# A change to a kernel

A Trainium2 kernel in raw Bass. Each change is traced through the code before it is run; then its result is given, and at the end why.

## The inputs

From the reference program:

~~~python
kernel_name = 'mk_decoder_postln_d1_seqx_r8_305cf8'
~~~

The reference program's inputs, by name, type and shape:

~~~text
x: float32 [2, 512, 128]
ctx_1024: float32 [2, 154, 128]
L0_attn_Wq: float32 [128, 128]
L0_attn_Wk: float32 [128, 128]
L0_attn_Wv: float32 [128, 128]
L0_attn_Wo: float32 [128, 128]
L0_attn_bo: float32 [128]
L0_xattn_Wq: float32 [128, 128]
L0_xattn_bq: float32 [128]
L0_xattn_Wk: float32 [128, 128]
L0_xattn_bk: float32 [128]
L0_xattn_Wv: float32 [128, 128]
L0_xattn_bv: float32 [128]
L0_xattn_Wo: float32 [128, 128]
L0_xattn_bo: float32 [128]
L0_ffn_gate_w: float32 [15, 128]
L0_ffn_fc1_w: float32 [15, 256, 128]
L0_ffn_fc1_b: float32 [15, 256]
L0_ffn_geglu_mult: float32 [15, 128]
L0_ffn_fc2_w: float32 [15, 128, 128]
L0_ffn_fc2_b: float32 [15, 128]
L0_ffn_s_fc1_w: float32 [512, 128]
L0_ffn_s_fc1_b: float32 [512]
L0_ffn_s_geglu_mult: float32 [256]
L0_ffn_s_fc2_w: float32 [128, 256]
L0_ffn_s_fc2_b: float32 [128]
~~~

## The kernel

This version passes the check below. Parts that the changes do not touch are left out, as marked.

~~~python
from contextlib import ExitStack
import concourse.bass as bass
from concourse import mybir
F32 = mybir.dt.float32
F32R = mybir.dt.float32r
BF16 = mybir.dt.bfloat16
ALU = mybir.AluOpType
ACT = mybir.ActivationFunctionType
AX = mybir.AxisListType
P = 128
D = 128
B, N = 2, 512
NT = B * N // P
TPB = N // P
H, DH = 16, 8
NS = 154
C2 = NS - P
QA = N - NS
QB0 = QA - 2 * P
QB = P - QB0
G = 4
E = 15
U = 17
LNEPS = 1e-5
EPS = 1e-6
NEG = -1e10
PAD = -3e38
# ... lines 28 to 38 stand in the diff
        def sb(name, shape, dt=F32):
            return ctx.enter_context(nc.sbuf_tensor(name, shape, dt))
        def sem(name):
            return ctx.enter_context(nc.semaphore(name))
        bank = [ctx.enter_context(nc.psum_tensor(f"bank{i}", [P, 512], F32)) for i in range(8)]
# ... lines 44 to 49 left out
        maskS = sb("maskS", [P, P], BF16)
        maskT = sb("maskT", [P, P], BF16)
# ... lines 52 to 58 stand in the diff
        wqs_sb = sb("wqs_sb", [P, G, P])
        wks_sb = sb("wks_sb", [P, G, P])
        bqk_sb = sb("bqk_sb", [P, 2, G])
        wv_sb = sb("wv_sb", [P, D])
# ... lines 63 to 82 stand in the diff
        mv = sb("mv", [P, NT, 2])
        lnv = sb("lnv", [P, NT])
        rstd = sb("rstd", [P, NT])
        x1 = sb("x1", [P, NT, D])
        x1b = osb[:].rearrange("p i t d -> p (i t) d")
        epsc = sb("epsc", [P, 1])
        vx = sb("vx", [P, B, 2, D])
        va = sb("va", [P, B, 2, H, 32])
# ... lines 91 to 97 left out
        hisk = sb("hisk", [P, G, B * NS], F32R)
        hisq = hisk
# ... lines 100 to 102 left out
        mA = sb("mA", [P, B, H])
        mB = sb("mB", [P, B, H])
        mmA = sb("mmA", [P, G, P])
# ... lines 106 to 114 stand in the diff
        rstd2 = sb("rstd2", [P, NT])
        y2 = x_sb
        x2 = xb
        x2hi = sb("x2hi", [P, B, N], F32R)
        x2lo = sb("x2lo", [P, B, N], F32R)
        ghi = sb("ghi", [P, 16], F32R)
        glo = sb("glo", [P, 16], F32R)
        LG = E + 5
        lg = sb("lg", [P, NT, LG])
        top = sb("top", [P, NT, 8])
        vals = sb("vals", [P, NT, 8])
        rep = sb("rep", [P, NT, LG])
        sel = sb("sel", [P, NT, E])
        dl = sb("dl", [P, NT, E])
        el = sb("el", [P, NT, E])
        em = sb("em", [P, NT, E])
        zs = sb("zs", [P, NT])
        s3 = sb("s3", [P, NT])
        dn = sb("dn", [P, NT])
        rd = sb("rd", [P, NT])
# ... lines 135 to 145 stand in the diff
        a = eq
        yT = qT
        st3 = sb("st3", [P, NT, 6])
# ... lines 149 to 157 stand in the diff
                 "kst_mm kst_full kst_his ks_ready qst_mm qst_full qst_his qs_ready x1T_mm x1T_ready "
                 "s_mm m_ready mhi_ready mlo_ready mt_mm sT_mm p_ready pv_mm oraw_ready db_mm rdx_ready "
# ... lines 160 to 166 stand in the diff
        block = ctx.enter_context(nc.Block())
        PAIRS = [(2, 3), (6, 7), (0, 1), (4, 5)]
        POS = {t: 2 * i + j for i, pr in enumerate(PAIRS) for j, t in enumerate(pr)}
# ... lines 170 to 174 left out
        X2BANK = [1, 7]
        LGBANK = [0, 6]
# ... lines 177 to 194 stand in the diff
                after.setdefault(n, []).append(step)
            return after
# ... lines 197 to 206 stand in the diff
        def slot(k):
            return k // G, k % G
        @block.sync
        def _(sp):
            sp.dma_start(wA_sb[:], wA).then_inc(S["ld_wA"], 16)
            sp.dma_start(ctx_sb[:], ctxT).then_inc(S["ld_ctx"], 16)
            sp.dma_start(wv_sb[:], wv).then_inc(S["ld_wv"], 16)
            sp.dma_start(wks_sb[:], wks).then_inc(S["ld_wks"], 16)
            sp.dma_start(bqk_sb[:, 0, :], bqs).then_inc(S["ld_bias"], 16)
            sp.dma_start(bqk_sb[:, 1, :], bks).then_inc(S["ld_bias"], 16)
            for i, v in enumerate((boA, bv, boX)):
                sp.dma_start(bo_bc[:, i, :], v.partition_broadcast(P)).then_inc(S["ld_bias"], 16)
            sp.dma_start(x_sb[:], x.rearrange("b (k p) d -> p (b k) d", p=P)).then_inc(S["ld_x"], 16)
            sp.dma_start(wqs_sb[:], wqs).then_inc(S["ld_wqs"], 16)
            sp.dma_start(wo_sb[:], wo).then_inc(S["ld_wo"], 16)
            sp.dma_start(wop_sb[:], wop).then_inc(S["ld_wop"], 16)
            sp.dma_start(gate_sb[:, 0:E], gateT).then_inc(S["ld_gate"], 16)
# ... lines 224 to 231 stand in the diff
            for s in range(B):
                if s:
# ... lines 234 to 247 stand in the diff
                sp.dma_start(out.rearrange("b (k p) d -> p (b k) d", p=P)[:, t:t + 2, :],
                             res[:, 2 * i:2 * i + 2, :]).then_inc(S["stored"], 16)
            sp.wait_ge(S["stored"], 64)
        @block.tensor
        def _(pe):
            mm = nc.tensor.matmul
            pe.wait_ge(S["ld_wA"], 16)
            pe.wait_ge(S["ld_xT0"], 16)
            for t in range(NT):
                if t == TPB:
                    pe.wait_ge(S["ld_xT1"], 16)
# ... lines 259 to 262 left out
            for b in range(B):
                mm(bank[4 + b][:], wA_sb[:, 0:D], xT_sb[:, b * N:(b + 1) * N], start=True, stop=True).then_inc(S["q_mm"], 1)
# ... lines 265 to 356 left out
            def scores(n):
                b, c = n // 8, CHUNKS[n % 8]
                bk = bank[sbank(n)]
# ... lines 360 to 389 left out
            def scores_T(n):
                b, c = divmod(n, 8)
                bk = bank[2 + n % 2]
# ... lines 393 to 412 left out
            def pv(b, u):
# ... lines 414 to 418 left out
                for w in range(G):
                    k = G * u + w
                    mm(o[32 * w:32 * w + 32, :], va[:, b, 0, k, :], pT1[:, b, k, :], start=(u % 2 == 0), stop=False,
                       skip_group_check=True, tile_position=(0, 32 * w))
                for w in range(G):
                    k = G * u + w
                    r = mm(o[32 * w:32 * w + 32, P:NS], va[0:C2, b, 1, k, :], pT2[0:C2, b, k, :], start=False, stop=True,
                           skip_group_check=True, tile_position=(0, 32 * w))
# ... lines 427 to 435 left out
            def wo_x(b):
# ... lines 437 to 457 left out
            def router(s):
# ... lines 459 to 470 left out
            def comb_transposes(s):
# ... lines 472 to 498 left out
            for c in range(8):
# ... lines 500 to 502 left out
                if c == XC:
                    comb_transposes(0)
# ... lines 505 to 508 left out
                if c == XJ:
                    wo_x(0)
                if c >= 3 and c % 2:
# ... lines 512 to 536 stand in the diff
            def gated_bias(s):
                pe.wait_ge(S["cT_ready"], s + 1)
                pe.wait_ge(S["ld_small"], 48)
                mm(bank[OUTBANK[s]][:], b2_sb[:], combT[:, s, :], start=False, stop=False, skip_group_check=True)
            def y_transposes(s):
                for k in range(TPB):
                    if k % 2 == 0:
# ... lines 544 to 558 stand in the diff
            pe.wait_ge(S["c_ident16"], 2)
            residual(0)
            gated_bias(0)
# ... lines 562 to 570 stand in the diff
            pool.memset(vsb[:, :, P:P + 1], 1.0).then_inc(S["c_misc"], 1)
            pool.memset(mcol[:], 1.0 / NS).then_inc(S["c_misc"], 1)
            pool.memset(epsc[:], LNEPS).then_inc(S["c_misc"], 1)
            pool.memset(headmask[:], 1.0).then_inc(S["c_headmask"], 1)
            pool.memset(ident[:], 0.0).then_inc(S["c_zero"], 1)
            pool.wait_ge(S["c_headmask"], 1)
            hm = headmask[:].rearrange("p (h d) -> p h d", d=DH)
            pool.affine_select(out=hm, in_=hm, compare_op=ALU.is_ge, fill=0.0, base=0,
                               pattern=[[-DH, H], [0, DH]], channel_multiplier=1).then_inc(S["c_headmask"], 1)
            pool.wait_ge(S["c_headmask"], 2)
            pool.affine_select(out=hm, in_=hm, compare_op=ALU.is_ge, fill=0.0, base=DH - 1,
                               pattern=[[DH, H], [0, DH]], channel_multiplier=-1).then_inc(S["c_headmask"], 1)
            pool.wait_ge(S["c_zero"], 1)
            pool.affine_select(out=ident[:], in_=ident[:], compare_op=ALU.not_equal, fill=1.0, base=0,
                               pattern=[[-1, P]], channel_multiplier=1).then_inc(S["c_ident"], 1)
            pool.memset(mv_t2[:], 0.0).then_inc(S["c_mvt0"], 1)
            pool.wait_ge(S["ld_x"], 16)
# ... lines 588 to 598 left out
            pool.wait_ge(S["c_selD0"], 1)
            sd = selD[:].rearrange("p (w c) -> p w c", c=32)
            pool.affine_select(out=sd, in_=sd, compare_op=ALU.not_equal, fill=1.0, base=-DH,
                               pattern=[[-32, G], [0, 32]], channel_multiplier=1).then_inc(S["c_selD"], 1)
            pool.memset(mmA[:], 0.0).then_inc(S["c_mm0"], 1)
            pool.memset(mmB[:], 0.0).then_inc(S["c_mm0"], 1)
            pool.memset(va[:], 0.0).then_inc(S["c_va0"], 1)
            pool.wait_ge(S["c_va0"], 1)
            pool.memset(va[:, :, :, :, DH:DH + 1], 1.0).then_inc(S["va_ready"], 1)
            pool.wait_ge(S["vx_ready"], 2)
            for b in range(B):
                for c, n in enumerate((P, C2)):
                    pool.tensor_copy(va[0:n, b, c, :, 0:DH].rearrange("p (v g) d -> p v g d", v=G),
                                     vx[0:n, b, c, :].rearrange("p (g v d) -> p v g d", g=G, v=G))                        .then_inc(S["va_ready"], 1)
            for g in range(G):
                pool.wait_ge(S["kst_full"], g + 1)
                pool.wait_ge(S["lomask_ready"], 2)
# ... lines 616 to 626 stand in the diff
                pool.tensor_tensor(y2[:, t, :], x1[:, t, :], cb[:, t // TPB, :], ALU.add).then_inc(S["y2a_ready"], 1)
# ... lines 628 to 659 stand in the diff
            for i in range(4):
                dve.wait_ge(S["ek_done"], i + 1)
# ... lines 662 to 664 left out
                dve.scalar_tensor_tensor(out=ksb[:, 2 * i:2 * i + 2, :],
                                         in0=bank[i][:].rearrange("p (t n) -> p t n", t=2)[:, :, 0:P], scalar=0.0,
                                         in1=ek[:, i, :, :], op0=ALU.max, op1=add_).then_inc(S["k_ready"], 1)
            for b in range(B):
                dve.wait_ge(S["eq_done"], b + 1)
                dve.tensor_scalar(eq[:, b, :], eq[:, b, :], 1.0, None, ALU.min).then_inc(S["eqmin_done"], 1)
                dve.wait_ge(S["eqmin_done"], b + 1)
                dve.scalar_tensor_tensor(out=qT[:, b, :], in0=bank[4 + b][:], scalar=0.0, in1=eq[:, b, :],
                                         op0=ALU.max, op1=add_).then_inc(S["q_ready"], 1)
            dve.wait_ge(S["c_headmask"], 3)
            for b in range(B):
                dve.wait_ge(S["kvs_mm"], b + 1)
# ... lines 677 to 684 left out
            dve.tensor_reduce(lomask[:, 0:1], hw[:, :, 2:4, 0], AX.XY, add_).then_inc(S["lomask_ready"], 1)
            dve.tensor_reduce(lomask[:, 1:2], hw[:, :, 1, 0], AX.X, add_).then_inc(S["lomask_ready"], 1)
# ... lines 687 to 730 left out
            dve.tensor_copy(ident16[:], ident[:]).then_inc(S["c_ident16"], 1)
            dve.tensor_copy(maskS[:], maskf[:, 0, :]).then_inc(S["c_mask16"], 1)
            dve.tensor_copy(maskT[:], maskf[:, 1, :]).then_inc(S["c_mask16"], 1)
# ... lines 734 to 742 left out
            def maxima(n):
                b, c = n // 8, CHUNKS[n % 8]
                bk = bank[sbank(n)]
# ... lines 746 to 749 left out
            def maxima_split(b, part):
                if part:
                    dve.wait_ge(S["mt_mm"], b + 1)
                    for hf in range(2):
                        q = qs[:, 2 * hf:2 * hf + 2, b * NS:(b + 1) * NS]
                        dve.tensor_tensor(q, bank[6 + hf][:, 0:2 * NS].rearrange("p (g n) -> p g n", g=2), q.bitcast(F32), add_)\
                            .then_inc(S["qm_ready"], 1)
                    return
                dve.wait_ge(S["m_ready"], 16 * (b + 1))
                dve.wait_ge(S["c_mm0"], 2)
                if b:
                    dve.wait_ge(S["mt_mm"], 1)
                views = [(t[0:r].rearrange("p g (v c) -> p g v c", v=G), m[0:r, b, :].rearrange("p (v g) -> p g v", v=G))
                         for t, m, r in ((mmA, mA, P), (mmB, mB, QB))]
                for to, m in views:
                    dve.tensor_scalar(to[:, :, :, 3 * DH].bitcast(F32R), m, -1.0, None, mul_).then_inc(S["mhi_ready"], 1)
                for n, (to, m) in enumerate(views):
                    dve.wait_ge(S["mhi_ready"], 2 * b + n + 1)
                    dve.scalar_tensor_tensor(out=to[:, :, :, 3 * DH + 1], in0=m, scalar=-1.0, in1=to[:, :, :, 3 * DH],
                                             op0=mul_, op1=sub_).then_inc(S["mlo_ready"], 1)
            def second_norm(tiles, n0):
                stats(lambda t: y2[:, t, :], st2, mv2, tiles, n0, "st2_done", "mv2_ready")
# ... lines 772 to 789 stand in the diff
                    dve.wait_ge(S["rdx_ready"], 2 * b + hf + 1)
                    dve.tensor_tensor(on[:, b, 2 * hf:2 * hf + 2, QB0:2 * P], oraw[:, b, 2 * hf:2 * hf + 2, :],
                                      rdx[:, b, 2 * hf:2 * hf + 2, :], mul_).then_inc(S["on_ready"], 1)
            def attended(b, apply_=True):
                dve.wait_ge(S["wox_mm"], b + 1)
                dve.wait_ge(S["x1b_ready"], 2 * b + 2)
                t = b * TPB + 2
                dve.tensor_tensor(y2[:, t:t + 2, :], bank[WOXBANK[b]][:, 0:2 * P].rearrange("p (t d) -> p t d", t=2), x1b[:, t:t + 2, :], add_)                    .then_inc(S["y2_ready"], 1)
                dve.wait_ge(S["y2_ready"], b + 1)
                second_norm((t, t + 1), 4 + 2 * b)
                if apply_:
                    second_apply((t, t + 1), 2 + b)
            def x2_split(b):
                dve.wait_ge(S["x2hi_ready"], b + 1)
                dve.tensor_tensor(x2lo[:, b, :], bank[X2BANK[b]][:], x2hi[:, b, :].bitcast(F32), sub_).then_inc(S["x2lo_ready"], 1)
            def gates_logits(b):
                T = slice(b * TPB, (b + 1) * TPB)
                dve.wait_ge(S["lg_mm"], b + 1)
                dve.wait_ge(S["c_lg0"], 2)
                dve.tensor_copy(lg[:, T, 0:E], bank[LGBANK[b]][:, 0:TPB * 16].rearrange("p (t e) -> p t e", e=16)[:, :, 0:E])                    .then_inc(S["lg_ready"], 1)
            def gates(b):
                T = slice(b * TPB, (b + 1) * TPB)
                dve.wait_ge(S["lg_ready"], b + 1)
                for t in range(b * TPB, (b + 1) * TPB):
                    dve.max(top[:, t, :], lg[:, t, 0:E]).then_inc(S["top_ready"], 1)
                dve.wait_ge(S["top_ready"], TPB * (b + 1))
                dve.tensor_copy(vals[:, T, 0:3], top[:, T, 0:3]).then_inc(S["vals_ready"], 1)
                dve.tensor_tensor(dl[:, T, :], lg[:, T, 0:E], top[:, T, 0:1].broadcast_to([P, TPB, E]), sub_).then_inc(S["dl_ready"], 1)
                dve.wait_ge(S["vals_ready"], b + 1)
                for t in range(b * TPB, (b + 1) * TPB):
                    dve.match_replace(rep[:, t, :], vals[:, t, :], lg[:, t, :], PAD).then_inc(S["rep_ready"], 1)
                dve.wait_ge(S["rep_ready"], TPB * (b + 1))
                dve.tensor_tensor(sel[:, T, :], rep[:, T, 0:E], lg[:, T, 0:E], ALU.not_equal).then_inc(S["sel_ready"], 1)
                dve.wait_ge(S["el_ready"], b + 1)
                dve.wait_ge(S["sel_ready"], b + 1)
                dve.tensor_tensor(em[:, T, :], el[:, T, :], sel[:, T, :], mul_).then_inc(S["em_ready"], 1)
                dve.tensor_reduce(zs[:, T], el[:, T, :], AX.X, add_).then_inc(S["zs_ready"], 1)
                dve.wait_ge(S["em_ready"], b + 1)
                dve.tensor_reduce(s3[:, T], em[:, T, :], AX.X, add_).then_inc(S["s3_ready"], 1)
                dve.wait_ge(S["s3_ready"], b + 1)
                dve.wait_ge(S["zs_ready"], b + 1)
                dve.scalar_tensor_tensor(out=dn[:, T], in0=zs[:, T], scalar=1e-20, in1=s3[:, T], op0=mul_, op1=add_)                    .then_inc(S["dn_ready"], 1)
                dve.wait_ge(S["dn_ready"], b + 1)
                dve.reciprocal(rd[:, T], dn[:, T]).then_inc(S["rd_ready"], 1)
                dve.wait_ge(S["rd_ready"], b + 1)
                dve.wait_ge(S["c_comb0"], 1)
                dve.tensor_tensor(comb[:, T, 0:E], em[:, T, :], rd[:, T].unsqueeze(2).broadcast_to([P, TPB, E]), mul_)                    .then_inc(S["comb_ready"], 1)
            for n in range(8):
                maxima(n)
                if n == 4:
# ... lines 840 to 843 left out
                    dve.tensor_tensor(glo[:], gate_sb[:], ghi[:].bitcast(F32), sub_).then_inc(S["g_lo"], 1)
                    dve.tensor_copy(identr[:], ident[:]).then_inc(S["c_ident16"], 1)
# ... lines 846 to 849 left out
            for n in range(9, 16):
                maxima(n)
                if n == XN:
                    dve.wait_ge(S["y2a_ready"], 4)
                    second_norm((0, 1, 4, 5), 0)
                if n == XN + 1:
                    second_apply((0, 1, 4, 5), 1)
            maxima_split(1, 0)
            if XD == 0:
                x2_split(0)
            maxima_split(1, 1)
# ... lines 861 to 873 stand in the diff
            attended(0, apply_=False)
            if XK < 17:
                second_apply((2, 3), 2)
# ... lines 877 to 913 stand in the diff
                src = lambda t: bank[6 + t // TPB][:, (t % TPB) * P:(t % TPB + 1) * P]
                stats(src, st3, mv3, T, 4 * b, "st3_done", "mv3_ready")
            def third_apply(b):
                T = range(b * TPB, (b + 1) * TPB)
# ... lines 918 to 931 stand in the diff
        @block.scalar
        def _(act):
            def A(out, in_, f, **kw):
                return nc.scalar.activation(out, in_, f, **kw)
            for b in range(B):
                act.dma_start(xT_sb[:, b * N:(b + 1) * N], xT[:, b * N:(b + 1) * N]).then_inc(S[f"ld_xT{b}"], 16)
            act.preload_act_table_set("natural_log_exp_and_others")
            for i in range(4):
                o = bank[i][:].rearrange("p (t n) -> p t n", t=2)
                act.wait_ge(S["kv_mm"], i + 1)
                A(ek[:, i, :, :], o[:, :, 0:P], ACT.Exp).then_inc(S["ek_done"], 1)
                A(vsb[:, 2 * i:2 * i + 2, 0:P], o[:, :, P:2 * P], ACT.Copy).then_inc(S["v_ready"], 1)
            for b in range(B):
                act.wait_ge(S["q_mm"], b + 1)
                A(eq[:, b, :], bank[4 + b][:], ACT.Exp).then_inc(S["eq_done"], 1)
            def rsqrt(mv_view, ln_view, rs_view, n, names):
                act.wait_ge(S["c_misc"], 3)
# ... lines 949 to 970 left out
            for b in range(B):
                act.wait_ge(S["x1T_mm"], b + 1)
                A(x1T[:, b, :], bank[4 + b][:, QB0:2 * P], ACT.Copy).then_inc(S["x1T_ready"], 1)
            act.wait_ge(S["mv_ready"], 8)
            rsqrt(var_of(mv, 0), tiles_of(lnv, 0), tiles_of(rstd, 0), 2, ("lnv_done", "rstd_ready"))
            act.wait_ge(S["lomask_ready"], 2)
            for g in range(G):
                act.wait_ge(S["qst_full"], g + 1)
                A(hisq[:, g, :], fullq[:, g, :], ACT.Copy, scale=lomask[:, 0:1]).then_inc(S["qst_his"], 1)
            def probabilities(n):
                b, c = divmod(n, 8)
                bk = bank[2 + n % 2]
                act.wait_ge(S["sT_mm"], n + 1)
                A(pT1[:, b, 2 * c:2 * c + 2, :], bk[:, 0:2 * NS].rearrange("p (h n) -> p h n", h=2), ACT.Exp).then_inc(S["p_ready"], 1)
# ... lines 985 to 990 stand in the diff
                act.wait_ge(S["mv2_ready"], 6 + 2 * b)
                rsqrt(mv2[:, t, 1], lnv2[:, t], rstd2[:, t], 2 + b, ("lnv2_done", "rstd2_ready"))
            def x2_hi(b):
                act.wait_ge(S["x2T_mm"], b + 1)
                A(x2hi[:, b, :], bank[X2BANK[b]][:], ACT.Copy).then_inc(S["x2hi_ready"], 1)
            def gate_exp(b):
                T = slice(b * TPB, (b + 1) * TPB)
                act.wait_ge(S["dl_ready"], b + 1)
                A(el[:, T, :], dl[:, T, :], ACT.Exp).then_inc(S["el_ready"], 1)
            def comb_copy(s):
                act.wait_ge(S["cT_mm"], s + 1)
                A(combT[:, s, :], bank[CBANK[s]][0:16, :], ACT.Copy).then_inc(S["cT_ready"], 1)
            def den_inverse(b):
                for hf in range(2):
# ... lines 1005 to 1007 left out
                    A(rdx[:, b, 2 * hf:2 * hf + 2, :], bank[6 + hf][:, 0:2 * NS].rearrange("p (u n) -> p u n", u=2), ACT.Ln)\
                        .then_inc(S["rln_ready"], 1)
                for hf in range(2):
# ... lines 1011 to 1021 stand in the diff
                    act.wait_ge(S["mv2_ready"], 4)
                    rsqrt(var_of(mv2, 0), tiles_of(lnv2, 0), tiles_of(rstd2, 0), 1, ("lnv2_done", "rstd2_ready"))
                if n == XF:
                    x2_hi(0)
                if n == XG:
                    gate_exp(0)
                if n == XH:
# ... lines 1029 to 1040 stand in the diff
                    den_inverse(0)
                if n == XK:
                    attended_rsqrt(0)
            o_copy(1, 0)
            o_copy(1, 1)
            if XK == 16:
                attended_rsqrt(0)
# ... lines 1048 to 1072 stand in the diff
                act.preload_act_table_set("gelu_and_others")
            def yT_copy():
                act.wait_ge(S["fc2_mm"], U)
                A(yT[:, 0, :], bank[OUTBANK[0]][:], ACT.Copy).then_inc(S["yT0_ready"], 1)
            def third_rsqrt(b):
                t = slice(b * TPB, (b + 1) * TPB)
                act.wait_ge(S["mv3_ready"], 4 * b + 4)
                rsqrt(mv3[:, t, 1], lnv3[:, t], rstd3[:, t], b + 1, ("lnv3_done", "rstd3_ready"))
# ... lines 1081 to 1095 stand in the diff
                A(yT[:, 1, hf], bank[OUTBANK[1]][:, hf], ACT.Copy).then_inc(S["yT1_ready"], 1)
            third_rsqrt(1)
def kernel(**inputs):
# ... lines 1099 to 1101 left out
    I = {k: np.asarray(v) for k, v in inputs.items()}
    c = np.ascontiguousarray
    def stacked(w, last):
# ... lines 1105 to 1141 left out
    comb_dram = nc.dram_tensor("comb_d", (E, B, N), F32, kind="Internal").ap()
    out = nc.dram_tensor("out_d", (B, N, D), F32, kind="ExternalOutput").ap()
    build(nc, comb_dram=comb_dram, out=out, **args)
    r = run(nc, [{n + "_d": v for n, v in arrays.items()}], core_ids=[0])
    return r.results[0]["out_d"]
~~~

## The check

Each version is built for the chip and then run in the instruction-level simulator with its race detector on. The run must end, and the outputs must be finite and agree with the reference within bounds. A version can fail by a data race, a semaphore race, a deadlock, NaN or inf, wrong values, a read of memory that it has not written, or a refusal by the build. The simulator fills memory that was never written with NaN and refuses most reads of bytes that still belong to an earlier tile.

## Change 1, to the kernel above

~~~diff
--- before.py
+++ after.py
@@ -28,11 +28,12 @@
 SCALE = DH ** -0.5
 UPL = 4
 R = 4
-WSPLIT = P
 HK = [0,3,6,1,2,3,6,2,3,6]
 XA, XB, XC, XD, XE, XF, XG, XH, XI, XJ, XK, XL, XM, XN = 6, 11, 6, 1, 0, 6, 11, 14, 1, 7, 16, 6, 5, 11
 LAG = 3
-assert QB == C2 and QB0 + QB == P and U == 1 + UPL * 4
+SHARED = U - E
+WA = 12
+assert QB == C2 and QB0 + QB == P
 def build(nc, x, xT, ctxT, wA, boA, wqs, wks, bqs, bks, wv, bv, wo, wop, boX, gateT, w1T, b1, mult,
           w2T, b2, comb_dram, out):
     with ExitStack() as ctx:
@@ -52,7 +53,9 @@
         lomask = sb("lomask", [P, 2])
         mcol = sb("mcol", [P, 1])
         x_sb = sb("x_sb", [P, NT, D])
-        xT_sb = sb("xT_sb", [P, NT * P])
+        early = sb("early", [P, U * 2 * P + 48])
+        late = sb("late", [P, U * D])
+        xT_sb = early[:, 0:1024]
         wA_sb = sb("wA_sb", [P, 4 * D])
         ctx_sb = sb("ctx_sb", [P, B * NS])
         bo_bc = sb("bo_bc", [P, 3, D])
@@ -63,20 +66,20 @@
         wo_sb = sb("wo_sb", [P, D])
         wop_sb = sb("wop_sb", [P, G, D])
         gate_sb = sb("gate_sb", [P, 16])
-        w1_sb = sb("w1_sb", [P, U, 2 * P])
+        w1_sb = early[:, 0:U * 2 * P].rearrange("p (u n) -> p u n", u=U)
         b1_sb = sb("b1_sb", [P, U, 2])
         mult_sb = sb("mult_sb", [P, U])
-        w2_sb = sb("w2_sb", [P, U, D])
+        w2_sb = late[:].rearrange("p (u n) -> p u n", u=U)
         b2_sb = sb("b2_sb", [16, D])
         ek = sb("ek", [P, 4, 2, P])
-        ksb = sb("ksb", [P, NT, P])
-        vsb = sb("vsb", [P, NT, P + 1])
-        eq = sb("eq", [P, B, N])
-        qT = sb("qT", [P, B, N])
-        bd = sb("bd", [P, B, P + H])
+        ksb = early[:, 1024:2048].rearrange("p (t n) -> p t n", t=NT)
+        vsb = early[:, 2048:3080].rearrange("p (t n) -> p t n", t=NT)
+        eq = late[:, 0:1024].rearrange("p (b n) -> p b n", b=B)
+        qT = late[:, 1024:2048].rearrange("p (b n) -> p b n", b=B)
+        bd = early[:, 4104:4392].rearrange("p (b n) -> p b n", b=B)
         rden = sb("rden", [P, 4, 2, H])
         osb = sb("osb", [P, 4, 2, P])
-        oT = sb("oT", [P, 2, 4, P])
+        oT = early[:, 3080:4104].rearrange("p (h c n) -> p h c n", h=2, c=4)
         xb = sb("xb", [P, NT, D])
         y = sb("y", [P, NT, D])
         st = sb("st", [P, NT, 6])
@@ -106,9 +109,9 @@
         mmB = sb("mmB", [P, G, P])
         pT1 = sb("pT1", [P, B, H, NS])
         pT2 = sb("pT2", [P, B, H, C2])
-        oraw = sb("oraw", [P, B, G, NS])
+        oraw = early[:, 2048:2048 + B * G * NS].rearrange("p (b g n) -> p b g n", b=B, g=G)
         rdx = fullk[:].rearrange("p g (b n) -> p (g b n)", b=B).rearrange("p (b g n) -> p b g n", b=B, g=G)
-        on = sb("on", [P, B, G, 2 * P])
+        on = early[:, 0:2048].rearrange("p (b g n) -> p b g n", b=B, g=G)
         st2 = sb("st2", [P, NT, 6])
         mv2 = sb("mv2", [P, NT, 2])
         lnv2 = sb("lnv2", [P, NT])
@@ -135,11 +138,10 @@
         comb = sb("comb", [P, NT, 16])
         combT = sb("combT", [16, B, N])
         comb_bc = pT1[:].rearrange("p b h n -> p (b h n)")[:, 0:B * UPL * N].rearrange("p (s j n) -> p s j n", s=B, j=UPL)
-        w1hi = sb("w1hi", [P, R, 2 * P], F32R)
-        w1lo = hisk[:].rearrange("p g n -> p (g n)")[:, 0:R * 2 * P].rearrange("p (r n) -> p r n", r=R)
-        w2hi = sb("w2hi", [P, R, D], F32R)
-        w2lo = sb("w2lo", [P, R, D], F32R)
-        b1g = sb("b1g", [P, R])
+        w1hi = sb("w1hi", [P, U, 2 * P], F32R)
+        w1lo = sb("w1lo", [P, U, 2 * P], F32R)
+        w2hi = sb("w2hi", [P, U, D], F32R)
+        w2lo = sb("w2lo", [P, U, D], F32R)
         ahi = stacks[:].rearrange("p a g n -> p (a g n)")[:, 0:R * N].rearrange("p (r n) -> p r n", r=R)
         alo = sb("alo", [P, R, N], F32R)
         gl = ek[:].rearrange("p i t n -> p (i t n)").rearrange("p (s n) -> p s n", s=2)
@@ -149,9 +151,9 @@
         mv3 = sb("mv3", [P, NT, 2])
         lnv3 = sb("lnv3", [P, NT])
         rstd3 = sb("rstd3", [P, NT])
-        res = ksb
-        names = ("ld_xT0 ld_xT1 ld_wA ld_x ld_ctx ld_wks ld_wqs ld_bias ld_wv ld_wo ld_wop ld_gate ld_w1 ld_w2 ld_small "
-                 "b1g_ready c_mm0 c_mvt0 c_on0 c_gate0 c_lg0 c_comb0 c_selD0 lomask_ready y2a_ready yT0_ready yT1_ready c_ident c_ident16 c_headmask qm_ready rln_ready c_selD c_maskf c_mask16 c_misc c_va0 c_zero "
+        res = y
+        names = ("ld_xT0 ld_xT1 ld_wA ld_x ld_ctx ld_wks ld_wqs ld_bias ld_wv ld_wo ld_wop ld_gate ld_w1a ld_w1b ld_w2 ld_small "
+                 "c_mm0 c_mvt0 c_on0 c_gate0 c_lg0 c_comb0 c_selD0 lomask_ready y2a_ready yT0_ready yT1_ready c_ident c_ident16 c_headmask qm_ready rln_ready c_selD c_maskf c_mask16 c_misc c_va0 c_zero "
                  "kv_mm q_mm ek_done ekmin_done k_ready v_ready eq_done eqmin_done q_ready kvs_mm bd_ready bdk_ready "
                  "num_mm den_ready rden_ready o_ready oT_mm oT_ready wo_mm xb_ready y_ready st_done mv_ready lnv_done "
                  "rstd_ready x1_ready x1b_ready vx_mm vx_ready va_ready mean_mm mean_ready mvbc_ready cb_mm cb_ready "
@@ -160,7 +162,7 @@
                  "on_ready wox_mm y2_ready st2_done mv2_ready lnv2_done rstd2_ready x2_ready x2T_mm x2hi_ready x2lo_ready "
                  "g_hi g_lo lg_mm lg_ready top_ready vals_ready rep_ready sel_ready dl_ready el_ready em_ready zs_ready s3_ready dn_ready "
                  "rd_ready comb_ready cT_mm cT_ready comb_stored0 comb_stored1 "
-                 "w1hi_ready w1lo_ready w1glo_ready w2hi_ready w2lo_ready g_mm h_mm gelu_done gc_ready a_ready ahi_ready alo_ready fc2_mm "
+                 "w2m_ready w1hi_ready w1lo_ready w2hi_ready w2lo_ready g_mm h_mm gelu_done gc_ready a_ready ahi_ready alo_ready fc2_mm "
                  "yT_ready yt_mm y3_ready st3_done mv3_ready lnv3_done rstd3_ready res_ready stored").split()
         S = {n: sem(n) for n in names}
         slot_filled = [[sem(f"slot_filled{s}{j}") for j in range(UPL)] for s in range(B)]
@@ -177,18 +179,12 @@
         CBANK = [0, 7]
         WOXBANK = [1, 5]
         OUTBANK = [4, 5]
-        WALK = [(0, 7, False), (7, 15, True), (15, 22, False), (22, 30, True), (30, 2 * U, False)]
-        def walk(engine, item, after={}):
-            for n0, n1, loop in WALK:
-                if not loop:
-                    for n in range(n0, n1):
-                        item(n, n // U, n % U, n)
-                        for step in after.get(n, ()):
-                            step()
-                else:
-                    with engine.Fori(0, (n1 - n0) // UPL) as i:
-                        for j in range(UPL):
-                            item(UPL * i + (n0 + j), n0 // U, UPL * i + (n0 + j - U * (n0 // U)), n0 + j)
+        def after_item(n, after):
+            for step in after.get(n, ()):
+                step()
+        def gated(n):
+            s, u = divmod(n, U)
+            return s * E + u - SHARED + 1
         def hooks(*steps):
             after = {}
             for n, step in steps:
@@ -197,10 +193,6 @@
         def PE_AFTER(wo_x, attended_x2, router, comb_transposes, y_transposes):
             return hooks((HK[0], lambda: wo_x(1)), (HK[1], attended_x2), (HK[2], lambda: router(1)),
                          (15, lambda: comb_transposes(1)), (20, lambda: y_transposes(0)))
-        def back(n, s, u, k):
-            if isinstance(n, int):
-                return n - k, (n - k) // U, (n - k) % U
-            return n - k, s, u - k
         CHUNKS = [0, 2, 4, 6, 1, 3, 5, 7]
         def sbank(n):
             return n % 4 if n < 8 else n % 2
@@ -224,8 +216,13 @@
             sp.dma_start(b1_sb[:], b1).then_inc(S["ld_small"], 16)
             sp.dma_start(mult_sb[:], mult).then_inc(S["ld_small"], 16)
             sp.dma_start(b2_sb[:], b2).then_inc(S["ld_small"], 16)
-            sp.dma_start(w1_sb[:], w1T).then_inc(S["ld_w1"], 16)
+            sp.wait_ge(S["q_mm"], 2)
+            sp.wait_ge(S["kvs_mm"], 2)
+            sp.dma_start(w1_sb[:, 0:WA, :], w1T[:, 0:WA, :]).then_inc(S["ld_w1a"], 16)
+            sp.wait_ge(S["num_mm"], 4)
             sp.dma_start(w2_sb[:], w2T).then_inc(S["ld_w2"], 16)
+            sp.wait_ge(S["wo_mm"], 2)
+            sp.dma_start(w1_sb[:, WA:U, :], w1T[:, WA:U, :]).then_inc(S["ld_w1b"], 16)
             sp.wait_ge(S["cT_ready"], 1)
             sp.dma_start(comb_dram[:, 0, :], combT[0:E, 0, :]).then_inc(S["comb_stored0"], 16)
             sp.wait_ge(S["pv_mm"], 8)
@@ -234,14 +231,11 @@
                     sp.wait_ge(S["cT_ready"], 2)
                     sp.dma_start(comb_dram[:, 1, :], combT[0:E, 1, :]).then_inc(S["comb_stored1"], 16)
                 sp.wait_ge(S[f"comb_stored{s}"], 16)
-                for j in range(1, UPL):
-                    sp.dma_start(comb_bc[:, s, j, :], comb_dram[j - 1, s, :].partition_broadcast(P))\
-                        .then_inc(slot_filled[s][j], 16)
-                with sp.Fori(0, (U - 1) // UPL - 1) as i:
-                    for j in range(UPL):
-                        sp.wait_ge(S["gc_ready"], UPL * i + (j + 2 + U * s))
-                        sp.dma_start(comb_bc[:, s, j, :], comb_dram[bass.ds(UPL * i + (UPL + j - 1), 1), s, :].partition_broadcast(P))\
-                            .then_inc(slot_filled[s][j], 16)
+                for e in range(E):
+                    j = e % UPL
+                    if e >= UPL:
+                        sp.wait_ge(S["gc_ready"], s * E + e - UPL + 1)
+                    sp.dma_start(comb_bc[:, s, j, :], comb_dram[e, s, :].partition_broadcast(P)).then_inc(slot_filled[s][j], 16)
             for i in range(4):
                 sp.wait_ge(S["res_ready"], 2 * (i + 1))
                 t = ORDER2[2 * i]
@@ -512,25 +506,27 @@
                     pv(1, (c - 3) // 2)
             pv(1, 3)
             den_bc(1)
-            def fc1(n, s, r):
-                pe.wait_ge(S["w1hi_ready"], n + 1)
-                pe.wait_ge(S["w1lo_ready"], n + 1)
-                pe.wait_ge(S["w1glo_ready"], n + 1)
+            def fc1(n):
+                s, u = divmod(n, U)
+                if s == 0:
+                    pe.wait_ge(S["w1lo_ready"], u + 1)
                 for part, (c, signal) in enumerate(((slice(P, 2 * P), "g_mm"), (slice(0, P), "h_mm"))):
-                    bk = bank[2 * part + r % 2]
-                    if r >= 2:
+                    bk = bank[2 * part + n % 2]
+                    if n >= 2:
                         pe.wait_ge(S["gelu_done" if part == 0 else "a_ready"], n - 1)
-                    mm(bk[:], w1hi[:, r % R, c], x2hi[:, s, :], start=True, stop=False)
-                    mm(bk[:], w1hi[:, r % R, c], x2lo[:, s, :], start=False, stop=False)
-                    mm(bk[:], w1lo[:, r % R, c], x2hi[:, s, :], start=False, stop=True).then_inc(S[signal], 1)
-            def fc2(n, s, r, last=False):
-                pe.wait_ge(S["w2lo_ready"], n + 1)
+                    mm(bk[:], w1hi[:, u, c], x2hi[:, s, :], start=True, stop=False)
+                    mm(bk[:], w1hi[:, u, c], x2lo[:, s, :], start=False, stop=False)
+                    mm(bk[:], w1lo[:, u, c], x2hi[:, s, :], start=False, stop=True).then_inc(S[signal], 1)
+            def fc2(n):
+                s, u = divmod(n, U)
+                if s == 0:
+                    pe.wait_ge(S["w2lo_ready"], u + 1)
                 pe.wait_ge(S["alo_ready"], n + 1)
                 o = bank[OUTBANK[s]][:]
-                mm(o, w2hi[:, r % R, :], ahi[:, r % R, :], start=False, stop=False, skip_group_check=True)
-                mm(o, w2hi[:, r % R, :], alo[:, r % R, :], start=False, stop=False, skip_group_check=True)
-                i = mm(o, w2lo[:, r % R, :], ahi[:, r % R, :], start=False, stop=last, skip_group_check=True)
-                i.then_inc(S["fc2_mm"], 1)
+                mm(o, w2hi[:, u, :], ahi[:, n % R, :], start=False, stop=False, skip_group_check=True)
+                mm(o, w2hi[:, u, :], alo[:, n % R, :], start=False, stop=False, skip_group_check=True)
+                mm(o, w2lo[:, u, :], ahi[:, n % R, :], start=False, stop=(u == U - 1), skip_group_check=True)\
+                    .then_inc(S["fc2_mm"], 1)
             def residual(s):
                 mm(bank[OUTBANK[s]][:], identr[:], x2hi[:, s, :], start=True, stop=False, skip_group_check=True)
                 mm(bank[OUTBANK[s]][:], identr[:], x2lo[:, s, :], start=False, stop=False, skip_group_check=True)
@@ -544,15 +540,6 @@
                         pe.wait_ge(S[f"yT{s}_ready"], 1 + (s * k) // 2)
                     r = nc.tensor.transpose(bank[6 + s][:, k * P:(k + 1) * P], yT[:, s, k * P:(k + 1) * P], ident[:])
                 r.then_inc(S["yt_mm"], 1)
-            def ffn_item(n, s, u, r):
-                if isinstance(n, int) and n % U == 0 and n:
-                    pe.wait_ge(S["y2_ready"], 2)
-                    residual(1)
-                    gated_bias(1)
-                fc1(n, s, r)
-                if r >= LAG:
-                    m, ms, _ = back(n, s, u, LAG)
-                    fc2(m, ms, r - LAG, last=isinstance(m, int) and m == U - 1)
             def attended_x2():
                 x2_transposes(1, 0)
                 x2_transposes(1, 1)
@@ -562,9 +549,17 @@
             pe.wait_ge(S["cT_ready"], 1)
             pe.wait_ge(S["p_ready"], 32)
             pe.wait_ge(S["y2_ready"], 1)
-            walk(pe, ffn_item, PE_AFTER(wo_x, attended_x2, router, comb_transposes, y_transposes))
-            for m in range(2 * U - LAG, 2 * U):
-                fc2(m, 1, m, last=(m == 2 * U - 1))
+            after = PE_AFTER(wo_x, attended_x2, router, comb_transposes, y_transposes)
+            for n in range(2 * U + LAG):
+                if n == U:
+                    pe.wait_ge(S["y2_ready"], 2)
+                    residual(1)
+                    gated_bias(1)
+                if n < 2 * U:
+                    fc1(n)
+                if n >= LAG:
+                    fc2(n - LAG)
+                after_item(n, after)
             y_transposes(1)
         @block.gpsimd
         def _(pool):
@@ -616,11 +611,23 @@
                 pool.tensor_scalar(hisk[:, g, :], fullk[:, g, :], lomask[:, 1:2], None, ALU.mult).then_inc(S["kst_his"], 1)
                 pool.wait_ge(S["kst_his"], g + 1)
                 pool.tensor_tensor(ks[:, g, :], fullk[:, g, :], hisk[:, g, :].bitcast(F32), ALU.subtract)                    .then_inc(S["ks_ready"], 1)
-            pool.memset(on[:], 0.0).then_inc(S["c_on0"], 1)
             pool.memset(gate_sb[:, E:16], 0.0).then_inc(S["c_gate0"], 1)
             pool.memset(lg[:], PAD).then_inc(S["c_lg0"], 1)
             pool.memset(vals[:], PAD).then_inc(S["c_lg0"], 1)
             pool.memset(comb[:, :, E:16], 1.0).then_inc(S["c_comb0"], 1)
+            def w1lo_stage(u):
+                pool.wait_ge(S["w1hi_ready"], min(u // 4, 3) + 1)
+                pool.tensor_tensor(w1lo[:, u, :], w1_sb[:, u, :], w1hi[:, u, :].bitcast(F32), ALU.subtract).then_inc(S["w1lo_ready"], 1)
+            def w2lo_stage(u):
+                pool.wait_ge(S["w2hi_ready"], min(u // 4, 3) + 1)
+                pool.tensor_tensor(w2lo[:, u, :], w2_sb[:, u, :], w2hi[:, u, :].bitcast(F32), ALU.subtract).then_inc(S["w2lo_ready"], 1)
+            pool.wait_ge(S["ld_w2"], 16)
+            pool.wait_ge(S["ld_small"], 48)
+            for u in range(U):
+                pool.tensor_tensor(w2_sb[:, u, :], w2_sb[:, u, :], mult_sb[:, u:u + 1].broadcast_to([P, D]), ALU.mult)\
+                    .then_inc(S["w2m_ready"], 1)
+            for u in range(6):
+                w1lo_stage(u)
             for t in (0, 1, 4, 5):
                 pool.wait_ge(S["cb_ready"], 1)
                 pool.wait_ge(S["x1_ready"], POS[t] + 1)
@@ -628,32 +635,19 @@
             for n, t in enumerate((2, 3, 6, 7)):
                 pool.wait_ge(S["x1_ready"], POS[t] + 1)
                 pool.tensor_tensor(x1b[:, t, :], x1[:, t, :], bo_bc[:, 2, :], ALU.add).then_inc(S["x1b_ready"], 1)
-            def w1lo_stage(n, u, r):
-                pool.wait_ge(S["w1hi_ready"], n + 1)
-                pool.tensor_tensor(w1lo[:, r % R, 0:WSPLIT], w1_sb[:, bass.ds(u, 1), 0:WSPLIT].rearrange("p a n -> p (a n)"),
-                                   w1hi[:, r % R, 0:WSPLIT].bitcast(F32), ALU.subtract).then_inc(S["w1lo_ready"], 1)
-            pool.wait_ge(S["ld_w1"], 16)
-            for n in range(R):
-                w1lo_stage(n, n, n)
-            pool.wait_ge(S["pv_mm"], 8)
-            for s in range(B):
-                pool.memset(comb_bc[:, s, 0, :], 1.0).then_inc(slot_filled[s][0], 16)
-            def pool_item(n, s, u, r):
-                first = isinstance(n, int) and n % U == 0
-                pool.wait_ge(S["gelu_done"], n + 1)
-                static = isinstance(n, int)
-                off = (r - U * s - 1)
-                j = 0 if first else off % UPL
-                fill = 0 if first else (u - 1) // UPL if static else None
-                if static:
-                    pool.wait_ge(slot_filled[s][j], 16 * (fill + 1))
-                else:
-                    pool.wait_ge(slot_filled[s][j], 4 * u - 4 * (j + 1) + 16)
-                pool.tensor_tensor(gl[:, r % 2, :], gl[:, r % 2, :], comb_bc[:, s, j, :], ALU.mult).then_inc(S["gc_ready"], 1)
-                if r >= 2 and (not static or n + 2 < 2 * U):
-                    m, _, mu = back(n, s, u, -2)
-                    w1lo_stage(m, mu, r + 2)
-            walk(pool, pool_item)
+            for u in range(6, U):
+                w1lo_stage(u)
+            pool.wait_ge(S["w1lo_ready"], U)
+            pool.memset(on[:], 0.0).then_inc(S["c_on0"], 1)
+            for u in range(U):
+                w2lo_stage(u)
+            for n in range(2 * U):
+                s, u = divmod(n, U)
+                if u >= SHARED:
+                    e = u - SHARED
+                    pool.wait_ge(S["gelu_done"], n + 1)
+                    pool.wait_ge(slot_filled[s][e % UPL], 16 * (e // UPL + 1))
+                    pool.tensor_tensor(gl[:, n % 2, :], gl[:, n % 2, :], comb_bc[:, s, e % UPL, :], ALU.mult).then_inc(S["gc_ready"], 1)
         @block.vector
         def _(dve):
             sub_, add_, mul_ = ALU.subtract, ALU.add, ALU.mult
@@ -772,18 +766,6 @@
             def second_apply(tiles, n):
                 dve.wait_ge(S["rstd2_ready"], n)
                 apply(x2, lambda t: y2[:, t, :], mv2, rstd2, tiles, "x2_ready")
-            def w1glo_stage(n, u, r):
-                dve.wait_ge(S["w1hi_ready"], n + 1)
-                dve.tensor_tensor(w1lo[:, r % R, WSPLIT:], w1_sb[:, bass.ds(u, 1), WSPLIT:].rearrange("p a n -> p (a n)"),
-                                  w1hi[:, r % R, WSPLIT:].bitcast(F32), sub_).then_inc(S["w1glo_ready"], 1)
-            def b1g_stage(n, u, r):
-                dve.tensor_copy(b1g[:, r % R:r % R + 1], b1_sb[:, bass.ds(u, 1), 1:2].rearrange("p a b -> p (a b)"))\
-                    .then_inc(S["b1g_ready"], 1)
-            def w2lo_stage(n, u, r):
-                dve.wait_ge(S["w2hi_ready"], n + 1)
-                dve.scalar_tensor_tensor(out=w2lo[:, r % R, :], in0=w2_sb[:, bass.ds(u, 1), :].rearrange("p a n -> p (a n)"),
-                                         scalar=mult_sb[:, bass.ds(u, 1)], in1=w2hi[:, r % R, :].bitcast(F32), op0=mul_, op1=sub_)\
-                    .then_inc(S["w2lo_ready"], 1)
             def o_normalise(b):
                 dve.wait_ge(S["c_on0"], 1)
                 for hf in range(2):
@@ -861,13 +843,6 @@
             if XD == 1:
                 x2_split(0)
             dve.wait_ge(S["ld_small"], 48)
-            dve.wait_ge(S["ld_w1"], 16)
-            dve.wait_ge(S["ld_w2"], 16)
-            b1g_stage(0, 0, 0)
-            b1g_stage(1, 1, 1)
-            for n in range(R):
-                w1glo_stage(n, n, n)
-                w2lo_stage(n, n, n)
             gates_logits(0)
             gates(0)
             o_normalise(0)
@@ -877,37 +852,21 @@
             o_normalise(1)
             if XK == 17:
                 second_apply((2, 3), 2)
-            def act_product(n, u, r):
-                dve.wait_ge(S["gc_ready"], n + 1)
+            def act_product(n):
+                s, u = divmod(n, U)
+                if u >= SHARED:
+                    dve.wait_ge(S["gc_ready"], gated(n))
+                else:
+                    dve.wait_ge(S["gelu_done"], n + 1)
                 dve.wait_ge(S["h_mm"], n + 1)
-                if r >= 2:
+                if n >= 2:
                     dve.wait_ge(S["alo_ready"], n - 1)
-                dve.scalar_tensor_tensor(out=a[:, r % 2, :], in0=bank[2 + r % 2][:],
-                                         scalar=b1_sb[:, bass.ds(u, 1), 0:1].rearrange("p a b -> p (a b)"),
-                                         in1=gl[:, r % 2, :], op0=add_, op1=mul_).then_inc(S["a_ready"], 1)
-            def act_lo(n, r):
+                dve.scalar_tensor_tensor(out=a[:, n % 2, :], in0=bank[2 + n % 2][:], scalar=b1_sb[:, u, 0:1],
+                                         in1=gl[:, n % 2, :], op0=add_, op1=mul_).then_inc(S["a_ready"], 1)
+            def act_lo(n):
                 dve.wait_ge(S["ahi_ready"], n + 1)
-                dve.tensor_tensor(alo[:, r % R, :], a[:, r % 2, :], ahi[:, r % R, :].bitcast(F32), sub_)\
+                dve.tensor_tensor(alo[:, n % R, :], a[:, n % 2, :], ahi[:, n % R, :].bitcast(F32), sub_)\
                     .then_inc(S["alo_ready"], 1)
-            def dve_item(n, s, u, r):
-                static = isinstance(n, int)
-                if r >= 1:
-                    m, _, mu = back(n, s, u, 1)
-                    act_product(m, mu, r - 1)
-                if r >= 2:
-                    m, _, mu = back(n, s, u, 2)
-                    act_lo(m, r - 2)
-                if r >= 2:
-                    m, _, mu = back(n, s, u, 2)
-                    if r - 2 >= R:
-                        w2lo_stage(m, mu, r - 2)
-                    if not static or n + 2 < 2 * U:
-                        m, _, mu = back(n, s, u, -2)
-                        w1glo_stage(m, mu, r + 2)
-                        dve.wait_ge(S["gelu_done"], n - 1)
-                if not static or n + 2 < 2 * U:
-                    m, _, mu = back(n, s, u, -2)
-                    b1g_stage(m, mu, r + 2)
             def third_norm(b):
                 dve.wait_ge(S["yt_mm"], b + 1)
                 T = range(b * TPB, (b + 1) * TPB)
@@ -918,14 +877,14 @@
                 src = lambda t: bank[6 + t // TPB][:, (t % TPB) * P:(t % TPB + 1) * P]
                 dve.wait_ge(S["rstd3_ready"], b + 1)
                 apply(res, src, mv3, rstd3, T, "res_ready")
-            walk(dve, dve_item, hooks((HK[3], lambda: attended(1, apply_=False)), (HK[4], lambda: second_apply((6, 7), 3)),
-                                      (HK[5], lambda: x2_split(1)), (HK[6], lambda: (gates_logits(1), gates(1))), (21, lambda: third_norm(0))))
-            n = 2 * U - 1
-            act_lo(n - 1, n - 1)
-            act_product(n, U - 1, n)
-            w2lo_stage(n - 1, U - 2, n - 1)
-            w2lo_stage(n, U - 1, n)
-            act_lo(n, n)
+            after = hooks((HK[3], lambda: attended(1, apply_=False)), (HK[4], lambda: second_apply((6, 7), 3)),
+                          (HK[5], lambda: x2_split(1)), (HK[6], lambda: (gates_logits(1), gates(1))), (21, lambda: third_norm(0)))
+            for n in range(2 * U + 2):
+                if 1 <= n <= 2 * U:
+                    act_product(n - 1)
+                if n >= 2:
+                    act_lo(n - 2)
+                after_item(n, after)
             third_apply(0)
             third_norm(1)
             third_apply(1)
@@ -985,6 +944,7 @@
                 A(pT2[0:C2, b, 2 * c:2 * c + 2, :], bk[0:C2, 2 * NS:2 * NS + 2 * C2].rearrange("p (h n) -> p h n", h=2), ACT.Exp)                    .then_inc(S["p_ready"], 1)
             def o_copy(b, hf):
                 act.wait_ge(S["pv_mm"], 4 * b + 2 * hf + 2)
+                act.wait_ge(S["w1lo_ready"], U)
                 A(oraw[:, b, 2 * hf:2 * hf + 2, :], bank[4 + hf][:, 0:2 * NS].rearrange("p (u n) -> p u n", u=2), ACT.Copy)                    .then_inc(S["oraw_ready"], 1)
             def attended_rsqrt(b):
                 t = slice(b * TPB + 2, b * TPB + 4)
@@ -1011,11 +971,14 @@
                     act.wait_ge(S["rln_ready"], 2 * b + hf + 1)
                     A(rdx[:, b, 2 * hf:2 * hf + 2, :], rdx[:, b, 2 * hf:2 * hf + 2, :], ACT.Exp, scale=-1.0)\
                         .then_inc(S["rdx_ready"], 1)
-            def w1hi_stage(u, r):
-                A(w1hi[:, r % R, :], w1_sb[:, bass.ds(u, 1), :].rearrange("p a n -> p (a n)"), ACT.Copy).then_inc(S["w1hi_ready"], 1)
-            def w2hi_stage(u, r):
-                A(w2hi[:, r % R, :], w2_sb[:, bass.ds(u, 1), :].rearrange("p a n -> p (a n)"), ACT.Copy,
-                  scale=mult_sb[:, bass.ds(u, 1)]).then_inc(S["w2hi_ready"], 1)
+            act.wait_ge(S["ld_w1a"], 16)
+            for k in range(3):
+                A(w1hi[:, 4 * k:4 * k + 4, :], w1_sb[:, 4 * k:4 * k + 4, :], ACT.Copy).then_inc(S["w1hi_ready"], 1)
+            act.wait_ge(S["ld_w1b"], 16)
+            A(w1hi[:, WA:U, :], w1_sb[:, WA:U, :], ACT.Copy).then_inc(S["w1hi_ready"], 1)
+            for k, (u0, u1) in enumerate(((0, 4), (4, 8), (8, WA), (WA, U))):
+                act.wait_ge(S["w2m_ready"], u1)
+                A(w2hi[:, u0:u1, :], w2_sb[:, u0:u1, :], ACT.Copy).then_inc(S["w2hi_ready"], 1)
             for n in range(16):
                 probabilities(n)
                 if n == XI:
@@ -1029,12 +992,6 @@
                     comb_copy(0)
                 if n == 7:
                     o_copy(0, 0)
-                if XM <= n < XM + R:
-                    act.wait_ge(S["ld_w1"], 16)
-                    act.wait_ge(S["ld_w2"], 16)
-                    act.wait_ge(S["ld_small"], 48)
-                    w1hi_stage(n - XM, n - XM)
-                    w2hi_stage(n - XM, n - XM)
                 if n == 9:
                     o_copy(0, 1)
                 if n == 11:
@@ -1048,25 +1005,14 @@
             den_inverse(1)
             if XK == 17:
                 attended_rsqrt(0)
-            def gelu(n, r):
+            def gelu(n):
                 act.wait_ge(S["g_mm"], n + 1)
-                act.wait_ge(S["b1g_ready"], n + 1)
-                A(gl[:, r % 2, :], bank[r % 2][:], ACT.Gelu, bias=b1g[:, r % R:r % R + 1]).then_inc(S["gelu_done"], 1)
-            def act_hi(n, r):
+                A(gl[:, n % 2, :], bank[n % 2][:], ACT.Gelu, bias=b1_sb[:, n % U, 1:2]).then_inc(S["gelu_done"], 1)
+            def act_hi(n):
                 act.wait_ge(S["a_ready"], n + 1)
-                if r >= R:
+                if n >= R:
                     act.wait_ge(S["fc2_mm"], n - R + 1)
-                A(ahi[:, r % R, :], a[:, r % 2, :], ACT.Copy).then_inc(S["ahi_ready"], 1)
-            def act_item(n, s, u, r):
-                if r >= 2:
-                    m, _, mu = back(n, s, u, 2)
-                    act_hi(m, r - 2)
-                    if r - 2 >= R:
-                        w2hi_stage(mu, r - 2)
-                gelu(n, r)
-                if r >= 2 and (not isinstance(n, int) or n + 2 < 2 * U):
-                    _, _, mu = back(n, s, u, -2)
-                    w1hi_stage(mu, r + 2)
+                A(ahi[:, n % R, :], a[:, n % 2, :], ACT.Copy).then_inc(S["ahi_ready"], 1)
             def with_exp_table(step):
                 act.preload_act_table_set("natural_log_exp_and_others")
                 step()
@@ -1081,15 +1027,16 @@
             def comb_copy1():
                 comb_copy(1)
             act.preload_act_table_set("gelu_and_others")
-            walk(act, act_item, hooks((HK[7], lambda: with_exp_table(lambda: attended_rsqrt(1))), (HK[8], lambda: x2_hi(1)),
-                                      (HK[9], lambda: with_exp_table(lambda: gate_exp(1))), (15, comb_copy1),
-                                      (20, yT_copy)))
-            m = 2 * U - 1
-            act_hi(m - 1, m - 1)
-            w2hi_stage(U - 2, m - 1)
-            w2hi_stage(U - 1, m)
-            act.preload_act_table_set("natural_log_exp_and_others")
-            act_hi(m, m)
+            after = hooks((HK[7], lambda: with_exp_table(lambda: attended_rsqrt(1))), (HK[8], lambda: x2_hi(1)),
+                          (HK[9], lambda: with_exp_table(lambda: gate_exp(1))), (15, comb_copy1), (20, yT_copy))
+            for n in range(2 * U + 2):
+                if n >= 2:
+                    act_hi(n - 2)
+                if n < 2 * U:
+                    gelu(n)
+                if n == 2 * U:
+                    act.preload_act_table_set("natural_log_exp_and_others")
+                after_item(n, after)
             third_rsqrt(0)
             act.wait_ge(S["fc2_mm"], 2 * U)
             for hf in (slice(0, 2 * P), slice(2 * P, N)):
~~~

### Trace

1. The hunks in order.
- Constants: WSPLIT goes; SHARED = 2 and WA = 12 arrive.
- `early` (4400 fp32) holds xT_sb at 0:1024 and w1_sb at 0:4352. `late` (2176) is added.
- w1_sb and w2_sb (late 0:2176) become views. So do ksb 1024:2048, vsb 2048:3080, oT 3080:4104, bd 4104:4392, eq late 0:1024 and qT late 1024:2048.
- oraw becomes early 2048:3280 and on becomes early 0:2048.
- w1hi, w1lo, w2hi and w2lo become full [P, 17, ...] buffers; b1g goes.
- res becomes y. ld_w1 splits into ld_w1a and ld_w1b; w2m_ready is new; b1g_ready and w1glo_ready go.
- `walk` and `back` give way to `after_item` and `gated`.
- SP gates the weight loads and streams 15 comb rows per sample.
- PE fc1/fc2 index by u and wait on weights only for s == 0.
- Pool scales w2 in place and makes both low parts. It clears `on` later and multiplies only for u >= 2.
- DVE loses its weight stages. ACT makes the high parts early, and o_copy waits `w1lo_ready` U.

2. Sizes. bd: 288 = 2 * 144, and P + H = 144. oraw: 2 * 4 * 154 = 1232, ending at 3280. vsb: 8 * 129 = 1032, ending at 3080. All views fit. For space, the replaced buffers sum to 73200 bytes per partition and the new ones to 17600 + 8704 + 2 * 17408 + 2 * 8704 = 78528, a growth of 5328. Some allocations are left out, so no exact total can be formed.

3. Does the first w1 load hit live bytes? `w1_sb[:, 0:WA, :]` is early 0:3072: xT, ksb and nearly all of vsb. SP waits q_mm 2 and kvs_mm 2. The last printed xT read is the matmul that raises q_mm, and the kv matmuls come earlier on PE, which completes in order. The kvs matmuls are the consumers of ksb and vsb, though their lines are left out. On what is printed, this is covered.

4. The second load writes 3072:4352 (vsb's tail, oT, bd) after `wo_mm` 2, and w2 writes late after `num_mm` 4. The producers of both counts are left out. Their names and the four osb pairs fit, and nothing printed contradicts them.

5. ACT and Pool weights. ACT waits ld_w1a, makes groups 0-3, 4-7 and 8-11, waits ld_w1b, then makes 12-16: four w1hi_ready increments. Pool `min(u // 4, 3) + 1` gives 1 at u = 0, 2 at u = 5 and 4 at u = 16. For w2, ACT waits w2m_ready 4, 8, 12, 17, and Pool makes 17 increments. w2lo at u = 16 waits w2hi_ready 4. Every count is reachable. Pool's second read of w2_sb follows its own product through w2m_ready, ACT and w2hi_ready, so it does not rely on Pool program order.

6. Does the new wait in o_copy close a cycle? At n == 7 ACT needs w1lo_ready 17. Pool must first pass cb_ready and x1_ready, and x1_ready needs rstd; both rstd groups are made on ACT before the w1hi copies. The lines producing cb_ready are left out. No cycle shows in print.

7. `on` and oraw over w1_sb. Pool waits `w1lo_ready` U and then clears early 0:2048 (u 0..7). ACT's reads of w1_sb are covered because w1lo at u = 16 waited w1hi_ready 4. oraw also follows w1lo_ready 17. fc1 reads only w1hi and w1lo. Thus the early region is ordered.

8. What else lives in `late`? The unchanged lines `a = eq` and `yT = qT` now place a at late 0:1024, which is w2_sb u 0..7, and yT at 1024:2048, which is u 8..15. Before the change, eq and qT were separate buffers. yT is written after `fc2_mm` U = 17; fc2(16) waited w2lo_ready 17, so all reads of w2_sb are over. That half is ordered.

9. The other half: is the write of a ordered after Pool's reads of w2_sb?
- Pool's read: `pool.tensor_tensor(w2lo[:, u, :], w2_sb[:, u, :], ...)`, issued after `pool.memset(on[:], 0.0).then_inc(S["c_on0"], 1)`.
- DVE's write: `out=a[:, n % 2, :]`. For n = 0 it covers late 0:512, u 0..3; for n = 1, late 512:1024, u 4..7.
- For n = 0 and n = 1, u < SHARED, so DVE waits `gelu_done` n + 1 and `h_mm` n + 1, and not gc_ready. The n >= 2 wait does not apply.

10. Do gelu_done or h_mm imply w2lo_ready?
- h_mm 1 comes from fc1(0), which waits w1lo_ready 1. PE before the loop waits cT_ready, p_ready 32 and y2_ready 1. y2_ready reaches back to c_on0, which Pool raises before the w2lo loop.
- fc2(0) is the first waiter on w2lo_ready, and PE calls it at n = 3, after fc1(0) and fc1(1).
- gelu(0) and gelu(1) wait g_mm only. ACT earlier waited w1lo_ready 17 and w2m_ready 17, both raised before the w2lo loop.
- DVE itself waits Pool's y2a_ready, x1b_ready and c_on0, all before that loop. The first Pool signal after the loop is gc_ready 1, which DVE first waits for in act_product(2).
So no chain of printed waits orders Pool's w2lo reads of u 0..7 before a[:, 0] and a[:, 1] are overwritten.

11. Is it harmful in time or only unordered? After c_on0, Pool has 17 subtractions of 128 elements, while DVE still has normalisation, output projection and norms to pass. The reads probably finish first, so values are likely right. The engines run in parallel and synchronise only through semaphores, as the Trainium skill says in its big-picture page; a likely finish time is not an order. A detector that follows semaphores sees a Pool read against a DVE write.

12. The remaining places.
- a's own reuse: act_product(2) waits alo_ready 1, and act_lo waits ahi_ready, so both readers are done.
- gl: gelu(n) follows act_hi(n - 2), which waits a_ready n - 1.
- ahi: act_hi waits fc2_mm n - 3 for n >= 4. alo follows through ahi_ready.
- gated(2) = 1 and gated(19) = 15 + 2 - 2 + 1 = 16, matching Pool's gc_ready.
- Comb slots: row e = 4 waits gc_ready 1, freeing slot 0; for s = 1, 16. Pool waits 16 * (e // 4 + 1). In step.
- b1_sb as gelu bias: ACT gets ld_small through w2m_ready.
- The last trips: PE runs fc2(33) at n = 36; DVE act_lo(33) and ACT act_hi(33) both run at n = 35. They match.

13. Weighing: the fault in steps 9 and 10 holds on every schedule as a missing order, since only c_on0 and earlier Pool signals reach DVE before it writes a. Deadlock, shapes and counts show nothing against the version, and the left-out counts num_mm and wo_mm are a smaller doubt. The forecast is a data race on the bytes shared by w2_sb and a, Pool's w2lo read against DVE's act_product(0) or act_product(1).

Verdict before the run: it fails with a data race (chance of passing: 12 in 100).

### Result

The version failed with a data race.

~~~text
RaceCondition: Single-core race (core 0)
WRITE(late) without proper synchronization with prior op READ(late) which is Pool instruction #87, but this WRITE is only synchronized with Pool instructions through #86.
Prior Instruction I-1303 :  PL TensorTensor wait:S[w2hi_ready]>=1 out=[dt.float32r@w2lo_set:[[2176, 128], [1, 128]]] in=[dt.float32@late_set:[[2176, 128], [1, 128]], dt.float32@w2hi_set:[[2176, 128], [1, 128]]] op=AluOpType.subtract  update:S[w2lo_ready]++1
Current Instruction I-1718 : DVE TensorScalarPtr wait:S[h_mm]>=1 out=[dt.float32@late_set:[[2176, 128], [1, 512]]] in=[dt.float32@bank2_set:[[512, 128], [1, 512]], dt.float32@b1_sb_set:[[34, 128], [1, 1]], dt.float32@ek_set:[[1024, 128], [1, 512]]] op0=AluOpType.add reverse0=False op1=AluOpType.mult reverse1=False apply_transpose=False is_tensor_scalar_addr=False is_scalar_tensor_tensor=True is_tensor_tensor_scan=False negate_second_output=False  update:S[a_ready]++1
~~~

## Trying a fix

Steps 9 and 10 found it: the Pool read of `late` that waits w2hi_ready 1 is w2lo_stage(0), and the DVE write of 512 elements is act_product(0). DVE lacks a wait on w2lo_ready; U before its loop covers act_product(1) too.

~~~diff
--- before.py
+++ after.py
@@ -880,4 +880,5 @@
             after = hooks((HK[3], lambda: attended(1, apply_=False)), (HK[4], lambda: second_apply((6, 7), 3)),
                           (HK[5], lambda: x2_split(1)), (HK[6], lambda: (gates_logits(1), gates(1))), (21, lambda: third_norm(0)))
+            dve.wait_ge(S["w2lo_ready"], U)
             for n in range(2 * U + 2):
                 if 1 <= n <= 2 * U:
~~~

All 17 Pool reads of w2_sb now precede the first write of a, and ACT's reads precede them through w2hi_ready. The count U is reachable: after `on` is cleared, Pool waits only on w2hi_ready, which ACT raises before its probabilities, so no cycle appears. yT stays ordered through fc2_mm. No space is added. What remains is a later fault hidden by this stop, such as y reused as res, whose early readers are partly left out. Chance of passing: 86 in 100.

The patched version passed the check.

The run confirms that the missing order was the fault; it was not run on a chip. The patch cures it: the subtractions end before `a` is written. U exceeds the need: count 4 covers n = 0 and 8 covers n = 1, so overlap with later stages is given up. "All 17 Pool reads of w2_sb" is false, since the scaling loop reads it 17 times too; those reads were ordered already, through w2m_ready and `c_on0`. Stages 0 to 3 all wait w2hi_ready 1, so that wait alone does not name w2lo_stage(0). It follows from the order of the code: `c_on0` is the last Pool signal that DVE has waited for, and the next Pool instruction after that memset is w2lo_stage(0), which fits #86 and #87.

## Why change 1 failed

The rule comes from the message and the big-picture page of the Trainium skill: engines synchronise only through semaphores, and unsynced concurrent access to one memory is a real hazard. Before the change `eq` and `w2_sb` were separate tensors, so the unchanged alias `a = eq` needed no such order. On a chip `w2lo` would be wrong if DVE came first.

The trace in hindsight. The forecast was right. Steps 8 to 10 decided it, and they hold.

The sums 73200 and 78528 recount, as do `gated(19)` = 16 and the final trips. Steps 3, 4 and 6 rest partly on left-out lines (kvs readers, `num_mm`, `wo_mm`, `cb_ready`, the other rsqrt). Step 11's "probably finish first" is a guess that no run shows. The patched version's pass, with the same views and counts, settles the doubts of steps 3, 4 and 6 for the simulator only; it forces the order that step 11 guesses at, so it does not show that guess.

To carry over. When a change folds separate buffers into views of one tensor, follow unchanged aliases such as `a = eq` into the new region. For each first write there, find a wait on the writer's side, direct or through a chain of other engines' waits, that can be met only after every reader of the old data on another engine has finished with the bytes written.
